# A change to a kernel

A Trainium2 kernel in Tile for eight cores. Each change is traced through the code before it is run; then its result is given, and at the end why.

## The inputs

From the reference program:

~~~python
kernel_name = 'mk_seq_preln_d1_jaxref_r8_7dd5a8'
~~~

The reference program's inputs, by name, type and shape, before any split over the cores:

~~~text
L0_attn_x: bfloat16 [8, 512, 128]
L0_attn_A: bfloat16 [128, 128]
L0_attn_B: bfloat16 [128, 128]
L0_attn_C: bfloat16 [128, 128]
L0_attn_gamma: bfloat16 [128]
L0_attn_beta: bfloat16 [128]
L0_ffn_Wqkv: bfloat16 [6, 128, 3072]
L0_ffn_q_scale: bfloat16 [6, 64]
L0_ffn_k_scale: bfloat16 [6, 64]
L0_ffn_Wo: bfloat16 [6, 1024, 128]
L0_ffn_ln_g: bfloat16 [6, 128]
L0_ffn_ln_b: bfloat16 [6, 128]
L0_ffn_W1: bfloat16 [6, 128, 682]
L0_ffn_b1: bfloat16 [6, 682]
L0_ffn_W2: bfloat16 [6, 341, 128]
L0_ffn_b2: bfloat16 [6, 128]
~~~

## The kernel

This version passes the check below.

~~~python
import ml_dtypes
import numpy as np
from concourse import mybir
from concourse.bass_isa import ReduceOp
F32 = mybir.dt.float32
BF = mybir.dt.bfloat16
I32 = mybir.dt.int32
ALU = mybir.AluOpType
ACT = mybir.ActivationFunctionType
AX = mybir.AxisListType
DEPTH = 6
S = 512
NB = 2
T = S // NB
DI = 341
CH = [(0, 128), (128, 128), (256, 85)]
EPS = 1e-5
W = 16
SCL = 2.0 ** 24
TINY = 2.0 ** -63
RMAX = 1e12 * 2.0 ** -12
OFF = 40.0
DS, VS, RS, YS = 2.0 ** -70, 2.0 ** -80, 2.0 ** 70, 2.0 ** -60
PRI = 600
NLE = "natural_log_exp_and_others"
def input_shard_spec():
    return {"L0_attn_x": (("core_a", "core_b", "hbm"), None, None)}
def _consts():
    p = np.arange(128)
    ident = np.eye(128)
    cen = np.eye(128) - 1.0 / 128
    avg = np.full((128, 128), 1.0 / 128)
    m32 = np.arange(32)
    ssel = (p[:, None] // 32 == m32[None, :] // 8).astype(float)
    rsel = np.concatenate([p[:, None] == 32 * g + 8 * (p[None, :] // 32) for g in range(4)], 1).astype(float)
    gsel = np.concatenate([p[:, None] == 32 * (2 * (p[None, :] // 64) + u) + 16 * j for u in range(2) for j in range(2)], 1).astype(float)
    dsel = np.tile(np.concatenate([m32 // 16 == 0, m32 // 16 == 1]).astype(float)[None], (128, 1))
    ones = np.ones((128, 64))
    k = p[:, None] % 64
    q = np.arange(96)[None, :]
    mask = np.where((q - k >= 0) & (q - k <= 32), OFF, -1e30)
    mask = np.tile(mask[:, None, :], (1, 2, 1)).reshape(128, 192)
    row = np.zeros((128, T))
    row[0] = 1
    id64 = (k == np.arange(64)[None, :]).astype(float)
    parts = [("ident", ident), ("cen", cen), ("avg", avg), ("ssel", ssel), ("rsel", rsel), ("gsel", gsel), ("ones", ones), ("dsel", dsel), ("dens", dsel * DS), ("id64", id64), ("mask", mask), ("row", row)]
    off = {}
    n = 0
    for name, v in parts:
        off[name] = (n, v.shape[1])
        n += v.shape[1]
    return np.concatenate([v for _, v in parts], 1).astype(ml_dtypes.bfloat16), off
def _rope():
    half = np.arange(0, 64, 2, dtype=np.float64)
    inv = 1.0 / 10000.0 ** (half / 64)
    t = np.arange(S, dtype=np.float64)
    fr = t[None, :] * inv[:, None]
    base = (half + 0.4 * 64) / (1.4 * 64)
    scale = base[:, None] ** ((t[None, :] - S // 2) / 16.0)
    c, s = np.cos(fr), np.sin(fr)
    nrm = 2.0 ** 12
    tab = np.concatenate([8 * nrm * c * scale, 8 * nrm * s * scale, nrm * c / scale, nrm * s / scale], 0)
    sign = np.where((np.arange(128) // 32) % 2 == 1, -1.0, 1.0)[:, None]
    return np.concatenate([tab, sign], 1).astype(np.float32)
def kernel(tc, ins, outs):
    nc = tc.nc
    PE, DV, AC, PL, SP = nc.tensor, nc.vector, nc.scalar, nc.gpsimd, nc.sync
    cst_np, off = _consts()
    cst_d = nc.inline_tensor(cst_np, name="cstb")
    rope_d = nc.inline_tensor(_rope(), name="ropetab")
    tab_d = nc.dram_tensor("tab_d", [DEPTH, 4, 32, 2, S], BF)
    x_in = ins["L0_attn_x"]
    with tc.sbuf_pool(name="k1", bufs=1) as kp:
        def C(n):
            o, w = off[n]
            return cst[:, o:o + w]
        cst = kp.tile([128, cst_np.shape[1]], BF, name="cst")
        xT = kp.tile([128, S], BF, name="xT")
        xnp = kp.tile([128, W + S], BF, name="xnp")
        abcT = kp.tile([128, 3, 128], BF, name="abcT")
        vcol = kp.tile([128, 20], F32, name="vcol")
        lnb_bf = kp.tile([128, 6], BF, name="lnb_bf")
        epst = kp.tile([128, 2], F32, name="epst")
        b1r = kp.tile([6, 2 * DI], BF, name="b1r")
        H = [kp.tile([128, 8, 64], BF, name=f"h{b}") for b in range(3)]
        mine = kp.tile([128, 4, 128], BF, name="mine")
        flag = kp.tile([1, 1], I32, name="flag")
        cnt = kp.tile([128, 1 + NB], F32, name="cnt")
        cntb = kp.tile([128, 1 + NB], BF, name="cntb")
        tot = kp.tile([1, 1], F32, name="tot")
        idn = C("ident")
        def layers(hsrc, exact):
            with (
                tc.sbuf_pool(name="w2", bufs=1 if exact else 2) as wp,
                tc.sbuf_pool(name="w1p", bufs=1) as w1p,
                tc.sbuf_pool(name="xp", bufs=2) as xp,
                tc.sbuf_pool(name="rp", bufs=1 if exact else 2) as rp,
                tc.psum_pool(name="pb", bufs=1) as pbig,
                tc.psum_pool(name="pp", bufs=2) as pproj,
                tc.psum_pool(name="pn", bufs=1) as pden,
                tc.psum_pool(name="pf", bufs=1) as pffn,
            ):
                def big(nm):
                    return pbig.tile([128, 2, 512], F32, name=nm)
                def one():
                    return pffn.tile([128, 512], F32, name="one")
                def ff():
                    return big("dp")[:, 0]
                def proj():
                    return pproj.tile([128, 512], F32, name="pj")
                def rstd_of(pc, n, pv):
                    sq = rp.tile([128, n], BF, name=f"lnsq{n}")
                    AC.activation(sq[:], pc, ACT.Square)
                    PE.matmul(pv, lhsT=C("avg"), rhs=sq[:], start=True, stop=True)
                    rs = rp.tile([128, n], F32, name=f"lnrs{n}")
                    AC.activation(rs[:], pv, ACT.Ln, bias=epst[:, 0:1])
                    AC.activation(rs[:], rs[:], ACT.Exp, scale=-0.5)
                    return rs
                x1 = w1p.tile([128, S], F32, name="x1")
                tmp = w1p.tile([128, S], F32, name="tmp0")
                x1b = w1p.tile([128, S], BF, name="x1b")
                Xv = [xp.tile([128, T], F32, name=f"xnew{b}") for b in range(NB)]
                pc = ff()
                PE.matmul(pc[:].rearrange("p (k j) -> p k j", j=8), lhsT=abcT[:, 2, :], rhs=hsrc, start=True, stop=False)
                PE.matmul(pc[:], lhsT=C("cen"), rhs=xnp[:, W:], start=False, stop=True)
                rs = rstd_of(pc[:], S, proj()[:])
                DV.tensor_tensor(out=tmp[:], in0=pc[:], in1=rs[:], op=ALU.mult)
                DV.tensor_scalar(out=tmp[:], in0=tmp[:], scalar1=vcol[:, 0:1], scalar2=vcol[:, 1:2], op0=ALU.mult, op1=ALU.add)
                DV.tensor_tensor(out=x1b[:], in0=tmp[:], in1=xT[:], op=ALU.add)
                PL.tensor_tensor(out=x1[:], in0=tmp[:], in1=xT[:], op=ALU.add)
                pc = ff()
                PE.matmul(pc[:], lhsT=C("cen"), rhs=x1b[:], start=True, stop=True)
                rs = rstd_of(pc[:], S, proj()[:])
                for b in range(NB):
                    DV.tensor_tensor(out=Xv[b][:], in0=pc[:, b * T:b * T + T], in1=rs[:, b * T:b * T + T], op=ALU.mult)
                def shifted(b, src, before, nm):
                    t = xp.tile([128, T + 1], BF, name=f"{nm}{b}")
                    if b == 0:
                        PL.memset(t[64:128, 0:1], 0.0)
                    else:
                        DV.tensor_copy(t[64:128, 0:1], before[64:128, T - 1:T])
                    DV.tensor_copy(t[64:128, 1:T + 1], src[64:128, :])
                    AC.activation(t[0:64, 0:T], src[0:64, :], ACT.Copy)
                    return t
                def load_w(l):
                    wl = wp.tile([128, 3072], BF, name="wqkv")
                    SP.dma_start(wl[:], ins["L0_ffn_Wqkv"][l])
                    tabs = wp.tile([128, 4, 2, S], BF, name="tabs")
                    for i in range(4):
                        SP.dma_start(tabs[32 * i:32 * i + 32], tab_d[l].rearrange("a f t s -> f a t s"))
                    w1l = wp.tile([128, 2 * DI], BF, name="w1")
                    SP.dma_start(w1l[:], ins["L0_ffn_W1"][l])
                    wol = wp.tile([128, 8, 128], BF, name="wo")
                    SP.dma_start(wol[:], ins["L0_ffn_Wo"][l].rearrange("(a p) d -> p a d", p=128))
                    w2l = wp.tile([128, 3, 128], BF, name="w2")
                    PL.memset(w2l[64:128, 2, :], 0.0)
                    SP.dma_start(w2l[:, 0:2, :], ins["L0_ffn_W2"][l, 0:256].rearrange("(a p) d -> p a d", p=128))
                    SP.dma_start(w2l[0:85, 2, :], ins["L0_ffn_W2"][l, 256:341])
                    wqk = wp.tile([128, 2, 4, 2, 128], BF, name="wqk")
                    for qk in range(2):
                        for t in range(2):
                            PL.tensor_copy(
                                wqk[:, qk, :, t, :].rearrange("p j (i f) -> p j i f", i=4),
                                wl[:, 1024 * qk:1024 * qk + 1024].rearrange("p (j i t f) -> p j i t f", j=4, i=4, t=2)[:, :, :, t, :])
                    w1g = wp.tile([128, 2, 384], BF, name="w1g")
                    b1f = wp.tile([128, 2, 384], BF, name="b1f")
                    PL.memset(w1g[:, :, DI:384], 0.0)
                    PL.tensor_scalar(out=w1g[:, :, 0:DI], in0=w1l[:].rearrange("p (a c) -> p a c", a=2), scalar1=vcol[:, 2 + l:3 + l], scalar2=None, op0=ALU.mult)
                    PL.memset(b1f[:], 0.0)
                    for half in range(2):
                        pb1 = proj()
                        PE.matmul(pb1[0:1, 0:DI], lhsT=idn[0:6, l:l + 1], rhs=b1r[:, half * DI:half * DI + DI], start=True, stop=False)
                        PE.matmul(pb1[0:1, 0:DI], lhsT=lnb_bf[:, l:l + 1], rhs=w1l[:, half * DI:half * DI + DI], start=False, stop=True)
                        DV.tensor_copy(b1f[0:1, half, 0:DI], pb1[0:1, 0:DI])
                    return wl, tabs, wol, w2l, wqk, w1g, b1f
                WLS = {}
                RES = [[None] * NB for _ in range(DEPTH + 1)]
                MID = [[None] * NB for _ in range(DEPTH)]
                RES[0] = Xv
                rots = {}
                vals = {}
                def front(l, b):
                    wl, tabs, wol, w2l, wqk, w1g, b1f = WLS[l]
                    t0 = b * T
                    X = RES[l]
                    with tc.high_priority(offset=PRI):
                        xs = shifted(b, X[b], X[b - 1] if b else None, "xsa")
                    rots[l, b, "xs"] = xs
                    parts = {}
                    rs = []
                    for sg in range(2):
                        pss = one()
                        for qk in (1, 0):
                            sb = rp.tile([128, 2, 2, T], BF, name=f"qsb{qk}{sg}")
                            sq = rp.tile([128, 2, 2, T], BF, name="qsq")
                            for jj in range(2):
                                pj = proj()
                                for t in range(2):
                                    PE.matmul(pj[:, t * T:t * T + T], lhsT=wqk[:, qk, 2 * sg + jj, t, :], rhs=xs[:, 0:T], start=True, stop=True)
                                AC.activation(sb[:, jj].rearrange("p t c -> p (t c)"), pj[:], ACT.Copy)
                                (PL if qk else DV).tensor_tensor(out=sq[:, jj], in0=sb[:, jj], in1=sb[:, jj], op=ALU.mult)
                                m = 32 * (2 * qk + jj)
                                for t in range(2):
                                    PE.matmul(pss[m:m + 32, 0:T], lhsT=C("ssel"), rhs=sq[:, jj, t, :], start=(t == 0), stop=(t == 1),
                                              skip_group_check=True, tile_position=(0, m))
                            parts[sg, qk] = sb
                        lr = rp.tile([128, T], F32, name="lr")
                        AC.activation(lr[:], pss[:, 0:T], ACT.Ln, scale=SCL, bias=epst[:, 1:2])
                        r = rp.tile([128, T], BF, name="r")
                        AC.activation(r[:], lr[:], ACT.Exp, scale=-0.5)
                        DV.tensor_scalar(out=r[:], in0=r[:], scalar1=RMAX, scalar2=None, op0=ALU.min)
                        rs.append(r)
                    for sg in range(2):
                        for qk in (1, 0):
                            sb = parts[sg, qk]
                            t1 = rp.tile([128, 2, 2, T], BF, name="t1")
                            t2 = rp.tile([128, 2, 2, T], BF, name="t2")
                            o = (rp if qk else w1p).tile([128, 2, 2, T], BF, name=f"rot{qk}{b}{sg}")
                            DV.tensor_tensor(out=t1[:], in0=sb[:], in1=tabs[:, 2 * qk, :, t0:t0 + T][:, None].to_broadcast([128, 2, 2, T]), op=ALU.mult)
                            DV.tensor_tensor(out=t2[:], in0=sb[:], in1=tabs[:, 2 * qk + 1, :, t0:t0 + T][:, None].to_broadcast([128, 2, 2, T]), op=ALU.mult)
                            DV.tensor_tensor(out=t1[:], in0=t1[:], in1=t2[:, :, ::-1, :], op=ALU.add)
                            pr = proj()
                            for jj in range(2):
                                g = 2 * qk + jj
                                PE.matmul(pr[:, jj * T:jj * T + T], lhsT=C("rsel")[:, 128 * g:128 * g + 128], rhs=rs[sg][:], start=True, stop=True)
                            DV.tensor_tensor(out=o[:], in0=t1[:], in1=pr[:].rearrange("p (j c) -> p j c", j=2)[:, :, None].to_broadcast([128, 2, 2, T]), op=ALU.mult)
                            rots[l, b, sg, qk] = o
                def values(l, b):
                    wl, tabs, wol, w2l, wqk, w1g, b1f = WLS[l]
                    xs = rots[l, b, "xs"]
                    wv = wl[:, 2048:3072].rearrange("c (j e d) -> c j e d", j=4, e=4)
                    vals[l, b] = []
                    for g in range(T // 64):
                        pv = proj()
                        for h in range(2):
                            PE.matmul(pv[64 * h:64 * h + 64, :].rearrange("k (j u d) -> k j u d", j=4, u=2),
                                      lhsT=xs[:, 64 * g:64 * g + 64],
                                      rhs=wv[:, :, 0::3, :] if h == 0 else wv[:, :, 1:3, :],
                                      start=True, stop=True)
                        v = rp.tile([128, 8, 64], BF, name=f"v{b}{g}")
                        AC.activation(v[:].rearrange("p a d -> p (a d)"), pv[:], ACT.Copy, scale=1.0 if exact else VS)
                        vals[l, b].append(v)
                def scores(l, b, sg):
                    NG = T // 64
                    q, k = rots[l, b, sg, 0], rots[l, b, sg, 1]
                    pieces = [(k, vals[l, b][g], g, 64 * g, 0, min(96, T - 64 * g)) for g in range(NG)]
                    tiles = [pieces[0:2], pieces[2:4]]
                    if b > 0:
                        tiles[0] = [(rots[l, b - 1, sg, 1], vals[l, b - 1][-1], NG - 1, 0, 64, 32)] + tiles[0]
                    pts = []
                    raw = []
                    if exact:
                        mx = w1p.tile([128, 2, 2, T], F32, name="mx")
                        DV.memset(mx[:], -3e38)
                    for ti, tl in enumerate(tiles):
                        sp = big("sp")
                        co = 0
                        places = []
                        for pi, (kt, v, kg, q0, m0, n) in enumerate(tl):
                            for u in range(2):
                                for h in range(2):
                                    PE.matmul(sp[64 * h:64 * h + 64, u, co:co + 2 * n].rearrange("p (j q) -> p j q", j=2),
                                              lhsT=C("id64")[64 * u:64 * u + 64, :],
                                              rhs=C("mask").rearrange("p (j q) -> p j q", j=2)[64 * u:64 * u + 64, :, m0:m0 + n],
                                              start=(pi == 0), stop=False, skip_group_check=True, tile_position=(64 * u, 64 * h))
                            places.append((kt, v, kg, q0, co, n))
                            co += 2 * n
                        for (kt, v, kg, q0, c, n) in places:
                            for j in range(2):
                                for t in range(2):
                                    for i in range(4):
                                        u = i // 2
                                        h = (i % 2) ^ u
                                        PE.matmul(sp[64 * h:64 * h + 64, u, c + j * n:c + j * n + n],
                                                  lhsT=kt[32 * i:32 * i + 32, j, t, 64 * kg:64 * kg + 64],
                                                  rhs=q[32 * i:32 * i + 32, j, t, q0:q0 + n],
                                                  start=False, stop=(t == 1), skip_group_check=True,
                                                  tile_position=(32 * i, 64 * h))
                        pt = rp.tile([128, 2, 448], BF, name=f"pt{ti}{sg}")
                        if exact:
                            sf = w1p.tile([128, 2, 448], F32, name=f"sf{ti}")
                            DV.memset(sf[:], -3e38)
                            DV.tensor_copy(sf[:, :, 0:co], sp[:, :, 0:co])
                            sm = w1p.tile([128, 2, 448], F32, name="sm")
                            sr = w1p.tile([128, 2, 448], F32, name="sr")
                            DV.memset(sm[:], -3e38)
                            DV.tensor_copy(sm[64:128, :, 0:co], sf[64:128, :, 0:co])
                            PL.partition_all_reduce(sr[:].rearrange("p u c -> p (u c)"), sm[:].rearrange("p u c -> p (u c)"), 128, ReduceOp.max)
                            PL.partition_all_reduce(sr[0:64].rearrange("p u c -> p (u c)"), sf[0:64].rearrange("p u c -> p (u c)"), 64, ReduceOp.max)
                            for (kt, v, kg, q0, c, n) in places:
                                DV.tensor_tensor(out=mx[:, :, :, q0:q0 + n], in0=mx[:, :, :, q0:q0 + n],
                                                 in1=sr[:, :, c:c + 2 * n].rearrange("p u (j q) -> p u j q", j=2), op=ALU.max)
                            raw.append((sf, pt, places))
                        else:
                            AC.activation(pt[:, :, 0:co], sp[:, :, 0:co], ACT.Exp)
                        for (kt, v, kg, q0, c, n) in places:
                            pts.append((pt, v, q0, c, n))
                    for sf, pt, places in raw:
                        for (kt, v, kg, q0, c, n) in places:
                            for u in range(2):
                                sv = sf[:, u, c:c + 2 * n].rearrange("p (j q) -> p j q", j=2)
                                DV.tensor_tensor(out=sv, in0=sv, in1=mx[:, u, :, q0:q0 + n], op=ALU.subtract)
                                AC.activation(pt[:, u, c:c + 2 * n], sf[:, u, c:c + 2 * n], ACT.Exp)
                    return pts
                def sums(sg, pts):
                    dn = pden.tile([128, 512], F32, name="dn")
                    for pi, (pt, v, q0, c, n) in enumerate(pts):
                        for jj in range(2):
                            for u in range(2):
                                for p in range(2):
                                    h = p ^ u
                                    m = 32 * (2 * p + u)
                                    PE.matmul(dn[m:m + 32, q0:q0 + n],
                                              lhsT=C("dsel" if exact else "dens")[64 * h:64 * h + 64, 32 * jj:32 * jj + 32],
                                              rhs=pt[64 * h:64 * h + 64, u, c + jj * n:c + jj * n + n],
                                              start=(pi == 0 and jj == 0), stop=True, skip_group_check=True,
                                              tile_position=(64 * h, m))
                    ld = rp.tile([128, T], F32, name="ld")
                    AC.activation(ld[:], dn[:, 0:T], ACT.Ln)
                    rc = rp.tile([128, T], BF, name="rc")
                    AC.activation(rc[:], ld[:], ACT.Exp, scale=-1.0)
                    return rc
                def weighted(sg, pts, rc, ot):
                    bc = big("sp")
                    for u in range(2):
                        for jj in range(2):
                            g = 2 * u + jj
                            PE.matmul(bc[:, u, jj * T:jj * T + T], lhsT=C("gsel")[:, 128 * g:128 * g + 128], rhs=rc[:], start=True, stop=True)
                    rd = rp.tile([128, 2, 512], BF, name="rden")
                    AC.activation(rd[:], bc[:], ACT.Copy)
                    po = big("dp")
                    for pi, (pt, v, q0, c, n) in enumerate(pts):
                        for jj in range(2):
                            for u in range(2):
                                for p in range(2):
                                    h = p ^ u
                                    PE.matmul(po[64 * p:64 * p + 64, u, jj * T + q0:jj * T + q0 + n],
                                              lhsT=v[64 * h:64 * h + 64, 2 * (2 * sg + jj) + u, :],
                                              rhs=pt[64 * h:64 * h + 64, u, c + jj * n:c + jj * n + n],
                                              start=(pi == 0 and jj == 0), stop=True, skip_group_check=True,
                                              tile_position=(64 * h, 64 * p))
                    DV.scalar_tensor_tensor(out=ot[:, sg].rearrange("p u j t -> p u (j t)"), in0=rd[:],
                                            scalar=1.0 if exact else RS, in1=po[:], op0=ALU.mult, op1=ALU.mult)
                def back(l, b):
                    ot = w1p.tile([128, 2, 2, 2, T], BF, name=f"ot{b}")
                    p0 = scores(l, b, 0)
                    c0 = sums(0, p0)
                    p1 = scores(l, b, 1)
                    weighted(0, p0, c0, ot)
                    c1 = sums(1, p1)
                    weighted(1, p1, c1, ot)
                    with tc.high_priority(offset=PRI):
                        wol = WLS[l][2]
                        py = ff()
                        for a in range(8):
                            j, u = a // 2, a % 2
                            PE.matmul(py[:, 0:T], lhsT=wol[:, a, :], rhs=ot[:, j // 2, u, j % 2, :], start=(a == 0), stop=(a == 7))
                        Xm = xp.tile([128, T], F32, name=f"xm{b}")
                        DV.scalar_tensor_tensor(out=Xm[:], in0=py[:, 0:T], scalar=1.0 if exact else YS, in1=RES[l][b][:], op0=ALU.mult, op1=ALU.add)
                        MID[l][b] = Xm
                def ffn(l, b):
                    wl, tabs, wol, w2l, wqk, w1g, b1f = WLS[l]
                    Xm = MID[l]
                    with tc.high_priority(offset=PRI):
                        xs = shifted(b, Xm[b], Xm[b - 1] if b else None, "xsf")
                        pc = ff()
                        PE.matmul(pc[:, 0:T], lhsT=C("cen"), rhs=xs[:, 0:T], start=True, stop=True)
                        rs = rstd_of(pc[:, 0:T], T, pc[:, T:2 * T])
                        xn = rp.tile([128, T], BF, name="xn")
                        DV.tensor_tensor(out=xn[:], in0=pc[:, 0:T], in1=rs[:], op=ALU.mult)
                        hh = rp.tile([128, 3 * T], BF, name="hh")
                        ge = rp.tile([128, 3 * T], BF, name="ge")
                        def up(o, half, ci):
                            PE.matmul(o, lhsT=b1f[:, half, 128 * ci:128 * ci + 128], rhs=C("row"), start=True, stop=False)
                            PE.matmul(o, lhsT=w1g[:, half, 128 * ci:128 * ci + 128], rhs=xn[:], start=False, stop=True)
                        g = big("dp").rearrange("p a c -> p (a c)")
                        a01 = proj()
                        for ci in range(3):
                            up(g[:, ci * T:ci * T + T], 1, ci)
                        up(g[:, 3 * T:], 0, 2)
                        for ci in range(2):
                            up(a01[:, ci * T:ci * T + T], 0, ci)
                        AC.activation(ge[:], g[:, 0:3 * T], ACT.Gelu)
                        ld = AC.preload_act_table_set(NLE)
                        tc.keep_in_program_order(ld)
                        DV.tensor_tensor(out=hh[:, 0:2 * T], in0=a01[:], in1=ge[:, 0:2 * T], op=ALU.mult)
                        DV.tensor_tensor(out=hh[:, 2 * T:], in0=g[:, 3 * T:], in1=ge[:, 2 * T:], op=ALU.mult)
                        py = ff()
                        for ci in range(3):
                            PE.matmul(py[:, 0:T], lhsT=w2l[:, ci, :], rhs=hh[:, ci * T:ci * T + T], start=(ci == 0), stop=(ci == 2))
                        Xn = xp.tile([128, T], F32, name=f"xnew{b}")
                        DV.scalar_tensor_tensor(out=Xn[:], in0=py[:, 0:T], scalar=vcol[:, 14 + l:15 + l], in1=Xm[b][:], op0=ALU.add, op1=ALU.add)
                    RES[l + 1][b] = Xn
                if exact:
                    for l in range(DEPTH):
                        WLS[l] = load_w(l)
                        for b in range(NB):
                            for task in (front, values, back, ffn):
                                task(l, b)
                else:
                    WLS[0] = load_w(0)
                    for l in range(DEPTH + 1):
                        for task, dl, b in ((front, 0, 0), (values, 0, 0), (ffn, 1, 1), (back, 0, 0), (front, 0, 1), (values, 0, 1),
                                            (ffn, 0, 0), (back, 0, 1)):
                            if 0 <= l - dl < DEPTH:
                                task(l - dl, b)
                            if task is ffn and dl and l + 1 < DEPTH:
                                WLS[l + 1] = load_w(l + 1)
                Xv = RES[DEPTH]
                for b in range(NB):
                    xo = rp.tile([128, T], BF, name="xo")
                    DV.tensor_tensor(out=xo[:], in0=Xv[b][:], in1=x1[:, b * T:b * T + T], op=ALU.add)
                    if not exact:
                        fin = rp.tile([128, T], BF, name="fin")
                        DV.tensor_scalar(out=fin[:], in0=xo[:], scalar1=0.0, scalar2=0.0, op0=ALU.mult, op1=ALU.is_equal)
                        DV.tensor_reduce(out=cnt[:, 1 + b:2 + b], in_=fin[:], axis=AX.X, op=ALU.add)
                    ps = proj()
                    for m in range(T // 128):
                        PE.matmul(ps[:, m * 128:m * 128 + 128], lhsT=xo[:, m * 128:m * 128 + 128], rhs=idn, start=True, stop=True)
                    AC.activation(mine[:, b * (T // 128):(b + 1) * (T // 128), :].rearrange("p m d -> p (m d)"), ps[:, 0:T], ACT.Copy)
        with (
            tc.sbuf_pool(name="s1", bufs=1) as sp1,
            tc.psum_pool(name="ps0", bufs=4) as pone0,
        ):
            def one():
                return pone0.tile([128, 512], F32, name="one0")
            xt = sp1.tile([128, 4, 128], BF, name="xt")
            AC.preload_act_table_set(NLE)
            SP.dma_start(xt[:], x_in[0].rearrange("(m p) d -> p m d", p=128))
            AC.dma_start(cst[:], cst_d[:, :])
            abc = sp1.tile([128, 3, 128], BF, name="abc")
            for i, n in enumerate("BAC"):
                SP.dma_start(abc[:, "ABC".index(n), :], ins["L0_attn_" + n][:, :])
            qk12 = sp1.tile([12, 2, 2, 32], BF, name="qk12")
            for i, n in enumerate("qk"):
                AC.dma_start(qk12[:, i], ins[f"L0_ffn_{n}_scale"].rearrange("l (t f) -> (l t) f", t=2)[:, None, :].to_broadcast([12, 2, 32]))
            rope = sp1.tile([128, S + 1], F32, name="rope")
            AC.dma_start(rope[:], rope_d[:, :])
            vec = sp1.tile([20, 128], BF, name="vec")
            SP.dma_start(vec[0:1, :], ins["L0_attn_gamma"][None, :])
            SP.dma_start(vec[1:2, :], ins["L0_attn_beta"][None, :])
            SP.dma_start(vec[2:8, :], ins["L0_ffn_ln_g"][:, :])
            SP.dma_start(vec[8:14, :], ins["L0_ffn_ln_b"][:, :])
            SP.dma_start(vec[14:20, :], ins["L0_ffn_b2"][:, :])
            SP.dma_start(b1r[:], ins["L0_ffn_b1"][:, :])
            DV.memset(epst[:, 0:1], EPS)
            DV.memset(epst[:, 1:2], TINY)
            DV.memset(xnp[:, 0:W], 0.0)
            ps = one()
            for m in range(4):
                PE.matmul(ps[:, m * 128:m * 128 + 128], lhsT=xt[:, m, :], rhs=idn, start=True, stop=True)
            DV.tensor_copy(xT[:], ps[:])
            pc = one()
            PE.matmul(pc[:], lhsT=C("cen"), rhs=xT[:], start=True, stop=True)
            sq = sp1.tile([128, S], BF, name="sq0")
            AC.activation(sq[:], pc[:], ACT.Square)
            pv = one()
            PE.matmul(pv[:], lhsT=C("avg"), rhs=sq[:], start=True, stop=True)
            rs = sp1.tile([128, S], F32, name="rs0")
            AC.activation(rs[:], pv[:], ACT.Ln, bias=epst[:, 0:1])
            AC.activation(rs[:], rs[:], ACT.Exp, scale=-0.5)
            DV.tensor_tensor(out=xnp[:, W:], in0=pc[:], in1=rs[:], op=ALU.mult)
            ps = one()
            PE.matmul(ps[:, 0:128], lhsT=abc[:, 0, :], rhs=idn, start=True, stop=True)
            PE.matmul(ps[:, 128:256], lhsT=abc[:, 1, :], rhs=idn, start=True, stop=True)
            PE.matmul(ps[:, 256:384], lhsT=abc[:, 2, :], rhs=C("cen"), start=True, stop=True)
            DV.tensor_copy(abcT[:].rearrange("p a b -> p (a b)"), ps[:, 0:384])
            prev = None
            for b in range(3):
                ph = one()
                PE.matmul(ph[:].rearrange("p (j k) -> p j k", j=8), lhsT=abcT[:, 1, :],
                          rhs=xnp[:, 8 * b:8 * b + 512].rearrange("p (k j) -> p j k", j=8),
                          start=True, stop=False, skip_group_check=True)
                for j in range(8):
                    sl = ph[:, j * 64:j * 64 + 64]
                    if prev is not None:
                        PE.matmul(sl, lhsT=abcT[:, 0, :], rhs=prev, start=False, stop=True, skip_group_check=True)
                    AC.activation(H[b][:, j, :], sl, ACT.Tanh)
                    prev = H[b][:, j, :]
            ps = one()
            PE.matmul(ps[:, 0:20], lhsT=vec[0:20, :], rhs=idn[0:20, 0:20], start=True, stop=True)
            DV.tensor_copy(vcol[:], ps[:, 0:20])
            DV.tensor_copy(lnb_bf[:], vcol[:, 8:14])
            ps = one()
            PE.matmul(ps[:, 0:12], lhsT=qk12[:].rearrange("k q d f -> k (q d f)"), rhs=idn[0:12, 0:12], start=True, stop=True)
            qksc = sp1.tile([128, DEPTH, 2], F32, name="qksc")
            DV.tensor_copy(qksc[:].rearrange("p a b -> p (a b)"), ps[:, 0:12])
            DV.tensor_tensor(out=qksc[:, :, 1], in0=qksc[:, :, 1], in1=rope[:, S:S + 1].to_broadcast([128, DEPTH]), op=ALU.mult)
            for l in range(DEPTH):
                tb = sp1.tile([128, 2, S], BF, name=f"tb{l}")
                for t in range(2):
                    PL.tensor_scalar(out=tb[:, t, :], in0=rope[:, 0:S], scalar1=qksc[:, l, t:t + 1], scalar2=None, op0=ALU.mult)
                AC.dma_start(tab_d[l].rearrange("a f t s -> (a f) t s"), tb[:])
            df = sp1.tile([128, 63], F32, name="df")
            DV.tensor_tensor(out=df[:], in0=H[1][:, 7, 1:64], in1=H[2][:, 7, 0:63], op=ALU.subtract)
            DV.tensor_tensor(out=df[:], in0=df[:], in1=df[:], op=ALU.mult)
            DV.tensor_scalar(out=df[:], in0=df[:], scalar1=2.0 ** -14, scalar2=None, op0=ALU.is_le)
            DV.tensor_reduce(out=cnt[:, 0:1], in_=df[:], axis=AX.X, op=ALU.add)
        layers(H[2][:].rearrange("p j k -> p k j"), False)
        with tc.psum_pool(name="pf", bufs=1) as pf:
            ps = pf.tile([1, 1 + NB], F32, name="pfin")
            DV.tensor_copy(cntb[:], cnt[:])
            PE.matmul(ps[:], lhsT=C("ones")[:, 0:1], rhs=cntb[:], start=True, stop=True)
            DV.tensor_reduce(out=tot[:], in_=ps[:], axis=AX.X, op=ALU.add)
            DV.tensor_scalar(out=flag[:], in0=tot[:], scalar1=float(128 * (63 + S)), scalar2=None, op0=ALU.not_equal)
        bad = nc.values_load(flag[0:1, 0:1], min_val=0, max_val=1, skip_runtime_bounds_check_because="the flag is a comparison result")
        with tc.If(bad != 0):
            HX = kp.tile([128, 64, 8], BF, name="hx")
            with tc.psum_pool(name="psx", bufs=1) as px:
                ph = px.tile([128, 512], F32, name="phx")
                PE.matmul(ph[:], lhsT=abcT[:, 1, :], rhs=xnp[:, W:], start=True, stop=False, skip_group_check=True)
                hx = HX[:].rearrange("p k j -> p (k j)")
                for i in range(S):
                    if i:
                        PE.matmul(ph[:, i:i + 1], lhsT=abcT[:, 0, :], rhs=hx[:, i - 1:i], start=False, stop=True, skip_group_check=True)
                    AC.activation(hx[:, i:i + 1], ph[:, i:i + 1], ACT.Tanh)
            layers(HX[:], True)
        every = kp.tile([128, 8, 512], BF, name="every")
        with tc.collective(replica_groups=[list(range(8))], shared_outs=[every[:]], sems=1) as cc:
            (recv,) = cc.sems
            cc.remote_dma_broadcast_einops(every[:], mine[:].rearrange("p m d -> p (m d)"), remote_sem=recv, repeat="R p f -> S p R f")
            cc.wait_inc(recv, 16, acquire=[every[:]])
        for r in range(8):
            (SP if r % 2 else AC).dma_start(outs[0][r].rearrange("(m p) d -> p m d", p=128), every[:, r, :].rearrange("p (m d) -> p m d", m=4))
~~~

## The check

Each version is built for the chip and then run in the instruction-level simulator with its race detector on. The run must end, and the outputs must be finite and agree with the reference within bounds. A version can fail by a data race, a semaphore race, a deadlock, NaN or inf, wrong values, a read of memory that it has not written, or a refusal by the build. The simulator fills memory that was never written with NaN and refuses most reads of bytes that still belong to an earlier tile. Tile gives a tile its slot at its first write; tiles of one tag take their slots in the order in which the code first writes them, while other ready work may be reordered; a deadlock over slots is found when the kernel is built.

## Change 1, to the kernel above

~~~diff
--- before.py
+++ after.py
@@ -103,9 +103,9 @@
                 def big(nm):
                     return pbig.tile([128, 2, 512], F32, name=nm)
                 def one():
-                    return pffn.tile([128, 512], F32, name="one")
+                    return pden.tile([128, 512], F32, name="nd")
                 def ff():
-                    return big("dp")[:, 0]
+                    return pffn.tile([128, 512], F32, name="ff")
                 def proj():
                     return pproj.tile([128, 512], F32, name="pj")
                 def rstd_of(pc, n, pv):
@@ -183,54 +183,48 @@
                     wl, tabs, wol, w2l, wqk, w1g, b1f = WLS[l]
                     t0 = b * T
                     X = RES[l]
-                    with tc.high_priority(offset=PRI):
-                        xs = shifted(b, X[b], X[b - 1] if b else None, "xsa")
-                    rots[l, b, "xs"] = xs
-                    parts = {}
-                    rs = []
-                    for sg in range(2):
+                    xs = shifted(b, X[b], X[b - 1] if b else None, "xsa")
+                    parts, sqs, rs = {}, {}, {}
+                    def project(sg, qk):
+                        sb = rp.tile([128, 2, 2, T], BF, name=f"qsb{qk}{sg}")
+                        sq = rp.tile([128, 2, 2, T], BF, name=f"qsq{qk}")
+                        for jj in range(2):
+                            pj = proj()
+                            for t in range(2):
+                                PE.matmul(pj[:, t * T:t * T + T], lhsT=wqk[:, qk, 2 * sg + jj, t, :], rhs=xs[:, 0:T], start=True, stop=True)
+                            AC.activation(sb[:, jj].rearrange("p t c -> p (t c)"), pj[:], ACT.Copy)
+                            (PL if qk else DV).tensor_tensor(out=sq[:, jj], in0=sb[:, jj], in1=sb[:, jj], op=ALU.mult)
+                        parts[sg, qk], sqs[sg, qk] = sb, sq
+                    def norm(sg):
                         pss = one()
-                        for qk in (1, 0):
-                            sb = rp.tile([128, 2, 2, T], BF, name=f"qsb{qk}{sg}")
-                            sq = rp.tile([128, 2, 2, T], BF, name="qsq")
-                            for jj in range(2):
-                                pj = proj()
-                                for t in range(2):
-                                    PE.matmul(pj[:, t * T:t * T + T], lhsT=wqk[:, qk, 2 * sg + jj, t, :], rhs=xs[:, 0:T], start=True, stop=True)
-                                AC.activation(sb[:, jj].rearrange("p t c -> p (t c)"), pj[:], ACT.Copy)
-                                (PL if qk else DV).tensor_tensor(out=sq[:, jj], in0=sb[:, jj], in1=sb[:, jj], op=ALU.mult)
-                                m = 32 * (2 * qk + jj)
-                                for t in range(2):
-                                    PE.matmul(pss[m:m + 32, 0:T], lhsT=C("ssel"), rhs=sq[:, jj, t, :], start=(t == 0), stop=(t == 1),
+                        for t in range(2):
+                            for qk in (1, 0):
+                                for jj in range(2):
+                                    m = 32 * (2 * qk + jj)
+                                    PE.matmul(pss[m:m + 32, 0:T], lhsT=C("ssel"), rhs=sqs[sg, qk][:, jj, t, :], start=(t == 0), stop=(t == 1),
                                               skip_group_check=True, tile_position=(0, m))
-                            parts[sg, qk] = sb
                         lr = rp.tile([128, T], F32, name="lr")
                         AC.activation(lr[:], pss[:, 0:T], ACT.Ln, scale=SCL, bias=epst[:, 1:2])
                         r = rp.tile([128, T], BF, name="r")
                         AC.activation(r[:], lr[:], ACT.Exp, scale=-0.5)
                         DV.tensor_scalar(out=r[:], in0=r[:], scalar1=RMAX, scalar2=None, op0=ALU.min)
-                        rs.append(r)
-                    for sg in range(2):
-                        for qk in (1, 0):
-                            sb = parts[sg, qk]
-                            t1 = rp.tile([128, 2, 2, T], BF, name="t1")
-                            t2 = rp.tile([128, 2, 2, T], BF, name="t2")
-                            o = (rp if qk else w1p).tile([128, 2, 2, T], BF, name=f"rot{qk}{b}{sg}")
-                            DV.tensor_tensor(out=t1[:], in0=sb[:], in1=tabs[:, 2 * qk, :, t0:t0 + T][:, None].to_broadcast([128, 2, 2, T]), op=ALU.mult)
-                            DV.tensor_tensor(out=t2[:], in0=sb[:], in1=tabs[:, 2 * qk + 1, :, t0:t0 + T][:, None].to_broadcast([128, 2, 2, T]), op=ALU.mult)
-                            DV.tensor_tensor(out=t1[:], in0=t1[:], in1=t2[:, :, ::-1, :], op=ALU.add)
-                            pr = proj()
-                            for jj in range(2):
-                                g = 2 * qk + jj
-                                PE.matmul(pr[:, jj * T:jj * T + T], lhsT=C("rsel")[:, 128 * g:128 * g + 128], rhs=rs[sg][:], start=True, stop=True)
-                            DV.tensor_tensor(out=o[:], in0=t1[:], in1=pr[:].rearrange("p (j c) -> p j c", j=2)[:, :, None].to_broadcast([128, 2, 2, T]), op=ALU.mult)
-                            rots[l, b, sg, qk] = o
-                def values(l, b):
-                    wl, tabs, wol, w2l, wqk, w1g, b1f = WLS[l]
-                    xs = rots[l, b, "xs"]
-                    wv = wl[:, 2048:3072].rearrange("c (j e d) -> c j e d", j=4, e=4)
-                    vals[l, b] = []
-                    for g in range(T // 64):
+                        rs[sg] = r
+                    def rotate(sg, qk):
+                        sb = parts[sg, qk]
+                        t1 = rp.tile([128, 2, 2, T], BF, name="t1")
+                        t2 = rp.tile([128, 2, 2, T], BF, name="t2")
+                        o = (rp if qk else w1p).tile([128, 2, 2, T], BF, name=f"rot{qk}{b}{sg}")
+                        DV.tensor_tensor(out=t1[:], in0=sb[:], in1=tabs[:, 2 * qk, :, t0:t0 + T][:, None].to_broadcast([128, 2, 2, T]), op=ALU.mult)
+                        DV.tensor_tensor(out=t2[:], in0=sb[:], in1=tabs[:, 2 * qk + 1, :, t0:t0 + T][:, None].to_broadcast([128, 2, 2, T]), op=ALU.mult)
+                        DV.tensor_tensor(out=t1[:], in0=t1[:], in1=t2[:, :, ::-1, :], op=ALU.add)
+                        pr = proj()
+                        for jj in range(2):
+                            g = 2 * qk + jj
+                            PE.matmul(pr[:, jj * T:jj * T + T], lhsT=C("rsel")[:, 128 * g:128 * g + 128], rhs=rs[sg][:], start=True, stop=True)
+                        DV.tensor_tensor(out=o[:], in0=t1[:], in1=pr[:].rearrange("p (j c) -> p j c", j=2)[:, :, None].to_broadcast([128, 2, 2, T]), op=ALU.mult)
+                        rots[l, b, sg, qk] = o
+                    def value(g):
+                        wv = wl[:, 2048:3072].rearrange("c (j e d) -> c j e d", j=4, e=4)
                         pv = proj()
                         for h in range(2):
                             PE.matmul(pv[64 * h:64 * h + 64, :].rearrange("k (j u d) -> k j u d", j=4, u=2),
@@ -240,14 +234,18 @@
                         v = rp.tile([128, 8, 64], BF, name=f"v{b}{g}")
                         AC.activation(v[:].rearrange("p a d -> p (a d)"), pv[:], ACT.Copy, scale=1.0 if exact else VS)
                         vals[l, b].append(v)
-                def scores(l, b, sg):
+                    vals[l, b] = []
+                    for f, *a in ((project, 0, 1), (project, 0, 0), (norm, 0), (project, 1, 1), (project, 1, 0), (norm, 1),
+                                  (rotate, 0, 1), (rotate, 0, 0), (value, 0), (value, 1), (rotate, 1, 1), (rotate, 1, 0), (value, 2), (value, 3)):
+                        f(*a)
+                        yield
+                def scores(l, b, sg, pts):
                     NG = T // 64
                     q, k = rots[l, b, sg, 0], rots[l, b, sg, 1]
                     pieces = [(k, vals[l, b][g], g, 64 * g, 0, min(96, T - 64 * g)) for g in range(NG)]
                     tiles = [pieces[0:2], pieces[2:4]]
                     if b > 0:
                         tiles[0] = [(rots[l, b - 1, sg, 1], vals[l, b - 1][-1], NG - 1, 0, 64, 32)] + tiles[0]
-                    pts = []
                     raw = []
                     if exact:
                         mx = w1p.tile([128, 2, 2, T], F32, name="mx")
@@ -295,15 +293,15 @@
                             AC.activation(pt[:, :, 0:co], sp[:, :, 0:co], ACT.Exp)
                         for (kt, v, kg, q0, c, n) in places:
                             pts.append((pt, v, q0, c, n))
+                        yield
                     for sf, pt, places in raw:
                         for (kt, v, kg, q0, c, n) in places:
                             for u in range(2):
                                 sv = sf[:, u, c:c + 2 * n].rearrange("p (j q) -> p j q", j=2)
                                 DV.tensor_tensor(out=sv, in0=sv, in1=mx[:, u, :, q0:q0 + n], op=ALU.subtract)
                                 AC.activation(pt[:, u, c:c + 2 * n], sf[:, u, c:c + 2 * n], ACT.Exp)
-                    return pts
                 def sums(sg, pts):
-                    dn = pden.tile([128, 512], F32, name="dn")
+                    dn = one()
                     for pi, (pt, v, q0, c, n) in enumerate(pts):
                         for jj in range(2):
                             for u in range(2):
@@ -342,70 +340,81 @@
                     DV.scalar_tensor_tensor(out=ot[:, sg].rearrange("p u j t -> p u (j t)"), in0=rd[:],
                                             scalar=1.0 if exact else RS, in1=po[:], op0=ALU.mult, op1=ALU.mult)
                 def back(l, b):
+                    wl, tabs, wol, w2l, wqk, w1g, b1f = WLS[l]
                     ot = w1p.tile([128, 2, 2, 2, T], BF, name=f"ot{b}")
-                    p0 = scores(l, b, 0)
+                    p0, p1 = [], []
+                    yield from scores(l, b, 0, p0)
                     c0 = sums(0, p0)
-                    p1 = scores(l, b, 1)
+                    yield
+                    yield from scores(l, b, 1, p1)
                     weighted(0, p0, c0, ot)
+                    yield
                     c1 = sums(1, p1)
+                    yield
                     weighted(1, p1, c1, ot)
-                    with tc.high_priority(offset=PRI):
-                        wol = WLS[l][2]
-                        py = ff()
-                        for a in range(8):
-                            j, u = a // 2, a % 2
-                            PE.matmul(py[:, 0:T], lhsT=wol[:, a, :], rhs=ot[:, j // 2, u, j % 2, :], start=(a == 0), stop=(a == 7))
-                        Xm = xp.tile([128, T], F32, name=f"xm{b}")
-                        DV.scalar_tensor_tensor(out=Xm[:], in0=py[:, 0:T], scalar=1.0 if exact else YS, in1=RES[l][b][:], op0=ALU.mult, op1=ALU.add)
-                        MID[l][b] = Xm
+                    yield
+                    py = ff()
+                    for a in range(8):
+                        j, u = a // 2, a % 2
+                        PE.matmul(py[:, 0:T], lhsT=wol[:, a, :], rhs=ot[:, j // 2, u, j % 2, :], start=(a == 0), stop=(a == 7))
+                    Xm = xp.tile([128, T], F32, name=f"xm{b}")
+                    DV.scalar_tensor_tensor(out=Xm[:], in0=py[:, 0:T], scalar=1.0 if exact else YS, in1=RES[l][b][:], op0=ALU.mult, op1=ALU.add)
+                    MID[l][b] = Xm
+                    yield
+                    yield from ffn(l, b)
                 def ffn(l, b):
                     wl, tabs, wol, w2l, wqk, w1g, b1f = WLS[l]
                     Xm = MID[l]
-                    with tc.high_priority(offset=PRI):
-                        xs = shifted(b, Xm[b], Xm[b - 1] if b else None, "xsf")
-                        pc = ff()
-                        PE.matmul(pc[:, 0:T], lhsT=C("cen"), rhs=xs[:, 0:T], start=True, stop=True)
-                        rs = rstd_of(pc[:, 0:T], T, pc[:, T:2 * T])
-                        xn = rp.tile([128, T], BF, name="xn")
-                        DV.tensor_tensor(out=xn[:], in0=pc[:, 0:T], in1=rs[:], op=ALU.mult)
-                        hh = rp.tile([128, 3 * T], BF, name="hh")
-                        ge = rp.tile([128, 3 * T], BF, name="ge")
-                        def up(o, half, ci):
-                            PE.matmul(o, lhsT=b1f[:, half, 128 * ci:128 * ci + 128], rhs=C("row"), start=True, stop=False)
-                            PE.matmul(o, lhsT=w1g[:, half, 128 * ci:128 * ci + 128], rhs=xn[:], start=False, stop=True)
-                        g = big("dp").rearrange("p a c -> p (a c)")
-                        a01 = proj()
-                        for ci in range(3):
-                            up(g[:, ci * T:ci * T + T], 1, ci)
-                        up(g[:, 3 * T:], 0, 2)
-                        for ci in range(2):
-                            up(a01[:, ci * T:ci * T + T], 0, ci)
-                        AC.activation(ge[:], g[:, 0:3 * T], ACT.Gelu)
-                        ld = AC.preload_act_table_set(NLE)
-                        tc.keep_in_program_order(ld)
-                        DV.tensor_tensor(out=hh[:, 0:2 * T], in0=a01[:], in1=ge[:, 0:2 * T], op=ALU.mult)
-                        DV.tensor_tensor(out=hh[:, 2 * T:], in0=g[:, 3 * T:], in1=ge[:, 2 * T:], op=ALU.mult)
-                        py = ff()
-                        for ci in range(3):
-                            PE.matmul(py[:, 0:T], lhsT=w2l[:, ci, :], rhs=hh[:, ci * T:ci * T + T], start=(ci == 0), stop=(ci == 2))
-                        Xn = xp.tile([128, T], F32, name=f"xnew{b}")
-                        DV.scalar_tensor_tensor(out=Xn[:], in0=py[:, 0:T], scalar=vcol[:, 14 + l:15 + l], in1=Xm[b][:], op0=ALU.add, op1=ALU.add)
+                    xs = shifted(b, Xm[b], Xm[b - 1] if b else None, "xsf")
+                    pc = ff()
+                    PE.matmul(pc[:, 0:T], lhsT=C("cen"), rhs=xs[:, 0:T], start=True, stop=True)
+                    rs = rstd_of(pc[:, 0:T], T, pc[:, T:2 * T])
+                    xn = rp.tile([128, T], BF, name="xn")
+                    DV.tensor_tensor(out=xn[:], in0=pc[:, 0:T], in1=rs[:], op=ALU.mult)
+                    yield
+                    hh = rp.tile([128, 3 * T], BF, name="hh")
+                    ge = rp.tile([128, 3 * T], BF, name="ge")
+                    def up(o, half, ci):
+                        PE.matmul(o, lhsT=b1f[:, half, 128 * ci:128 * ci + 128], rhs=C("row"), start=True, stop=False)
+                        PE.matmul(o, lhsT=w1g[:, half, 128 * ci:128 * ci + 128], rhs=xn[:], start=False, stop=True)
+                    g = big("sp").rearrange("p a c -> p (a c)")
+                    a01 = ff()
+                    for ci in range(3):
+                        up(g[:, ci * T:ci * T + T], 1, ci)
+                    up(g[:, 3 * T:], 0, 2)
+                    for ci in range(2):
+                        up(a01[:, ci * T:ci * T + T], 0, ci)
+                    AC.activation(ge[:], g[:, 0:3 * T], ACT.Gelu)
+                    ld = AC.preload_act_table_set(NLE)
+                    tc.keep_in_program_order(ld)
+                    DV.tensor_tensor(out=hh[:, 0:2 * T], in0=a01[:], in1=ge[:, 0:2 * T], op=ALU.mult)
+                    DV.tensor_tensor(out=hh[:, 2 * T:], in0=g[:, 3 * T:], in1=ge[:, 2 * T:], op=ALU.mult)
+                    yield
+                    py = ff()
+                    for ci in range(3):
+                        PE.matmul(py[:, 0:T], lhsT=w2l[:, ci, :], rhs=hh[:, ci * T:ci * T + T], start=(ci == 0), stop=(ci == 2))
+                    Xn = xp.tile([128, T], F32, name=f"xnew{b}")
+                    DV.scalar_tensor_tensor(out=Xn[:], in0=py[:, 0:T], scalar=vcol[:, 14 + l:15 + l], in1=Xm[b][:], op0=ALU.add, op1=ALU.add)
                     RES[l + 1][b] = Xn
-                if exact:
-                    for l in range(DEPTH):
-                        WLS[l] = load_w(l)
+                def merge(*gens):
+                    gens = [g for g in gens if g is not None]
+                    while gens:
+                        gens = [g for g in gens if next(g, True) is None]
+                WLS[0] = load_w(0)
+                for l in range(DEPTH):
+                    if exact:
+                        if l:
+                            WLS[l] = load_w(l)
                         for b in range(NB):
-                            for task in (front, values, back, ffn):
-                                task(l, b)
-                else:
-                    WLS[0] = load_w(0)
-                    for l in range(DEPTH + 1):
-                        for task, dl, b in ((front, 0, 0), (values, 0, 0), (ffn, 1, 1), (back, 0, 0), (front, 0, 1), (values, 0, 1),
-                                            (ffn, 0, 0), (back, 0, 1)):
-                            if 0 <= l - dl < DEPTH:
-                                task(l - dl, b)
-                            if task is ffn and dl and l + 1 < DEPTH:
-                                WLS[l + 1] = load_w(l + 1)
+                            merge(front(l, b))
+                            merge(back(l, b))
+                    else:
+                        merge(front(l, 0), back(l - 1, 1) if l else None)
+                        if l + 1 < DEPTH:
+                            WLS[l + 1] = load_w(l + 1)
+                        merge(front(l, 1), back(l, 0))
+                if not exact:
+                    merge(back(DEPTH - 1, 1))
                 Xv = RES[DEPTH]
                 for b in range(NB):
                     xo = rp.tile([128, T], BF, name="xo")
~~~

### Trace

1. The hunks, in order.
   - Helpers: `one()` moves to pool `pn` under tag "nd". `ff()` moves from bank 0 of "dp" to pool `pf` under tag "ff".
   - `front` becomes a generator with `project`, `norm`, `rotate` and `value`. Tag "qsq" becomes "qsq1" and "qsq0". The `values` task and the `"xs"` entry vanish.
   - `scores` becomes a generator that fills a passed list.
   - `sums` takes `one()`.
   - `back` yields between parts and ends in `ffn`. `ffn` uses "sp" for `g` and `ff()` for `a01`. The high-priority blocks go.
   - The driver becomes `merge` over pairs of generators.

2. PSUM space. `pb` holds "sp" and "dp" at two banks each, making 4. `pp` holds "pj" twice, making 2. `pn` holds "nd", 1, and `pf` holds "ff", 1. The sum is 8 banks, which is exactly what PSUM has.

3. Does a one-slot PSUM tile stay open across a yield, so that the other generator asks for the same tag?
   - "nd": `norm` allocates `pss` and its last read is the Ln into `lr`, all before the yield. `sums` reads `dn` in its Ln before returning.
   - "sp": `scores` exponentiates (or copies to `sf`) before its yield. `weighted` reads `bc` into `rd` at once. `g` is last read by the second `hh` product, before the yield.
   - "dp": `po` is read by the `scalar_tensor_tensor` that closes `weighted`.
   - "ff": `pc` is last read by the `xn` product. `a01` comes after it and is read by the first `hh` product, then `py`. In the prologue the first `pc` is read by the `tmp` product before the second is written.
   No such tile is held across a yield.

4. Generator order. `next(g, True)` gives None at a yield and True at the end, so a finished generator is dropped.
   - At l=0, `merge(front(0,0), None)` runs 14 steps. `load_w(1)` follows, then `merge(front(0,1), back(0,0))`.
   - `back(0,0)` needs `rots[0,0,*]` and four entries of `vals[0,0]`, all made by the earlier merge.
   - At l=1, `front(1,0)` reads `RES[1][0]`, set at the end of `back(0,0)`. `back(0,1)` reads `rots[0,1,*]` and `vals[0,0][-1]`, both present. `front(1,1)` reads `RES[1][1]`, set by `back(0,1)` in the merge just before.
   - At l=5 no weights are loaded, and `merge(back(5,1))` ends the run and sets `RES[6][1]`.
   Each generator body starts at its first `next`, after those values exist.

5. SBUF slots under interleaving.
   - `rot0{b}{sg}` has one slot. `front(l,1)` writes it after `back(l-1,1)` has been emitted whole. `front(l,0)` writes it after `back(l-1,0)`.
   - `rot10*` has two slots: `front(l,0)` writes one while `back(l-1,1)` reads the other. The same holds for `v0*`.
   - Weights have two slots: `load_w(l+1)` is emitted after `back(l-1,1)`, the last reader of set l-1.
   - `rc` has two slots and is used in turn.
   - In the exact pass `rp` has one slot. Does the second "r" wait for ever on the first? Its readers are the `rotate(0, ...)` matmuls, which need `qsb`, tables, `rs[0]` and a "pj" slot, but not the second `r`. Other ready work may be reordered, so they can run before the second `r` is written. That wait has an exit.
   - `lr`, `qsq1` and `qsq0` are consumed by `norm` before their next use.

6. Values. The new `norm` order issues t=0 to quadrants m=64, 96, 0, 32 with `start=True`, then t=1. The Trainium skill's PSUM page says a first matmul clears bits over its bank and the quadrants written, so the four groups do not clear each other. In `g`, each group's two matmuls finish before the next `start=True` in that bank, and cleared bits leave data alone. `v` keeps its scale, and the mask and exponentials are untouched. Operands stay legal: GpSimd squares `sb` from SBUF, and no GpSimd operand is in PSUM.

7. New SBUF storage: one extra "qsq" tag of 2·2·256·2 = 2048 bytes, twice in the first pass, so +4096. The pools are large, so the total is formed in bytes per partition.
   - `kp`: cst 2144 columns = 4288; xT 1024; xnp 1056; abcT 768; vcol 80; lnb 12; epst 8; b1r 1364; H 3072; mine 1024; small ones about 30; hx 1024; every 8192. About 21942.
   - `wp`: 6144+8192+1364+2048+768+4096+1536+1536 = 25684, twice = 51368.
   - `w1p`: x1 2048, tmp0 2048, x1b 1024, four rot0 8192, two ot 8192 = 21504.
   - `xp`: 2048+1028+1028+2048 = 6152, twice = 12304.
   - `rp`: LayerNorm tags 4608; qsb 8192; qsq 4096; lr 1024; r 512; t1 and t2 4096; rot1 8192; v 8192; pt 7168; ld 1024; rc 512; rden 2048; xn 512; hh and ge 3072; xo and fin 1024. Sum 54272, twice = 108544.
   Total: 21942+51368+21504+12304+108544 = 215662.

8. The limit. The Trainium skill's SBUF page gives 224 KiB active, less 16 KiB of descriptor scratch: about 208 KiB. The version before the change sums to 215662-4096 = 211566, which fits with about 1.4 KB spare. The changed one exceeds it by about 2670 bytes.

9. Does every term live at once? `hx` and `every` belong to `kp`, which stays open around `layers`, but their first writes come after the first `layers` pools close. If `kp` is one region for its lifetime, they count and the pools do not fit. If their 9216 bytes may reuse freed space, the total is 206446 and fits. The printed lines do not settle it. A pool opened first, with inner pools nested over it, suggests a fixed region. The exact pass has single-buffered `rp` and `wp`, so it is far below the limit.

10. Weighing. Order, slots, banks and values all close. The remaining fault is SBUF space: 215662 against about 212,800 if `kp` is a whole region, which would be refused at the build before anything runs. If it builds, the riskiest new access is `a01 = ff()` after `pc`, closed by the `xn` product that precedes it. The forecast leans to a refusal for space, with a considerable chance of a pass.

Verdict before the run: the build refuses it (chance of passing: 45 in 100).

### Result

The version was refused by the build.

~~~text
ValueError: Not enough space for pool "rp" with 106 kb per partition, max_allocated=0 in MemoryType.SB. There was 102.8125 kb per partition left
Pool allocated at kernel.py:114
~~~

## Trying a fix

Steps 7 to 10 found this fault: `rp` asks 106 KiB, step 7's 108544 bytes, and 102.8125 KiB is left. The per-`qk` tags of `sq` add 4 KiB. The first pass needs one tag with two slots; the single-buffered exact pass needs both tags.

~~~diff
--- before.py
+++ after.py
@@ -188,5 +188,5 @@
                     def project(sg, qk):
                         sb = rp.tile([128, 2, 2, T], BF, name=f"qsb{qk}{sg}")
-                        sq = rp.tile([128, 2, 2, T], BF, name=f"qsq{qk}")
+                        sq = rp.tile([128, 2, 2, T], BF, name=f"qsq{qk if exact else 0}")
                         for jj in range(2):
                             pj = proj()
~~~

`rp` falls to 102 KiB in the first pass and leaves 0.8125 KiB spare. Its two squares fill the two slots of "qsq0"; the third, from `project(1, 1)`, waits for `norm(0)`, which is emitted earlier, so no cycle arises. The exact pass keeps separate tags, and its second `r` waits as before. What remains is a fault of the interleaving that the refusal hid, such as a slot deadlock or a race; the traced orders make that less likely than a pass. Chance of passing: 82 in 100.

The patched version passed the check.

The pass confirms the space cause, and that neither the shared tag nor the interleaving deadlocks or races under the check; the patched version was not run on a chip. The patch cures the fault for the check. It gives up a second slot per square in the first pass, so `project(1, 1)` waits for `norm(0)`. "needs both tags" is untested for the exact pass. One-slot "qsq1" and "qsq0" in `w1p` would also fit by count, untried.

## Why change 1 failed

A pool reserves the sum of its tags times `bufs`, all at once, whatever is live at a given moment. The rule comes from the code and the build's message. Before the change the single shared "qsq" tag protected these lines: both squares of a group drew on the same two slots, and each was read by its own matmuls before the tag came round again.

On a chip. The build refuses this version, so no program exists and nothing reaches a chip.

The trace in hindsight. The forecast was right. Step 7 decided it with its `rp` sum.

Step 8 is off in two margins. "fits with about 1.4 KB spare" should be 832 bytes (105280 − 104448), and "exceeds it by about 2670 bytes" should be 3264. The pools other than `rp` take a few hundred bytes more than step 7's unpadded 107118.

Step 9's doubt is settled: were the 9216 bytes of `hx` and `every` not counted, about 9 KiB more would have been left, and `rp` would have fitted. Its other case, in which those bytes may reuse freed space, is not the one that applies. That step leaned on a guess about a fixed region, which proved right.

The slot and order checks of steps 3 to 5 could not be tested by the refused version. The pass of the patched version bears them out, with one shared tag for the squares in the first pass.

To carry over. When a change adds a tag to a pool, as by splitting one tag into two, multiply the added tile by that tag's `bufs` and add up every open pool in bytes, counting tiles of an outer pool that are written only after the inner pools close.
